# A change to a kernel

A Trainium2 kernel in Tile for eight cores. Each change is traced through the code before it is run; then its result is given, and at the end why.

## The inputs

From the reference program:

~~~python
kernel_name = 'mk_prb_d1_jaxref_r4_d49618'
~~~

The reference program's inputs, by name, type and shape, before any split over the cores:

~~~text
L0_attn_x: bfloat16 [8, 1024, 256]
L0_attn_W_in: bfloat16 [256, 512]
L0_attn_b_in: bfloat16 [512]
L0_attn_conv_w: bfloat16 [256, 1, 4]
L0_attn_conv_b: bfloat16 [256]
L0_attn_W_bc: bfloat16 [256, 32]
L0_attn_b_bc: bfloat16 [32]
L0_attn_W_dt: bfloat16 [256, 256]
L0_attn_b_dt: bfloat16 [256]
L0_attn_A_log: bfloat16 [256, 16]
L0_attn_D: bfloat16 [256]
L0_attn_W_out: bfloat16 [256, 256]
L0_attn_b_out: bfloat16 [256]
L0_attn_ln_g: bfloat16 [256]
L0_attn_ln_b: bfloat16 [256]
L0_ffn_gate_w: bfloat16 [256, 8]
L0_ffn_w1: bfloat16 [8, 256, 512]
L0_ffn_b1: bfloat16 [8, 512]
L0_ffn_ln1_g: bfloat16 [8, 512]
L0_ffn_ln1_b: bfloat16 [8, 512]
L0_ffn_w2: bfloat16 [8, 512, 256]
L0_ffn_b2: bfloat16 [8, 256]
L0_ffn_ln_g: bfloat16 [256]
L0_ffn_ln_b: bfloat16 [256]
~~~

## The kernel

This version passes the check below.

~~~python
from concourse import bass, mybir
from concourse.masks import make_identity
BF = mybir.dt.bfloat16
F32 = mybir.dt.float32
I32 = mybir.dt.int32
U32 = mybir.dt.uint32
ALU = mybir.AluOpType
ACT = mybir.ActivationFunctionType
AX = mybir.AxisListType
ENG = mybir.EngineType
EPS = 1e-5
NT = 8
NS = 23
BATCHES = [list(range(0, 6)), list(range(6, 12)), list(range(12, 18)), list(range(18, 23))]
LOOK = 12
def input_shard_spec():
    e8 = ("core_a", "core_b", "hbm")
    return {"L0_attn_x": (e8, None, None), "L0_ffn_w1": (e8, None, None), "L0_ffn_w2": (e8, None, None)}
def sync_dep(tc, a, b):
    tc.add_manual_dep(a.ins, b.ins.name, mybir.DependencyInfo(mybir.DependencyClass.Sync, mybir.DependencyReason.DATA), reason="dram rows")
def kernel(tc, ins, outs):
    nc = tc.nc
    V, S, G, T = nc.vector, nc.scalar, nc.gpsimd, nc.tensor
    dma = nc.sync.dma_start
    i_ = lambda n: ins["L0_" + n]
    with (
        tc.sbuf_pool(name="const", bufs=1) as cp,
        tc.sbuf_pool(name="work", bufs=1) as wp,
        tc.psum_pool(name="psum", bufs=1) as pp,
        tc.tile_pool(name="dram", bufs=1, space=bass.MemoryType.DRAM) as dp,
        tc.manual_schedule(engines={ENG.Activation, ENG.PE, ENG.DVE, ENG.Pool}),
    ):
        banks = [pp.tile([128, 512], F32, name=f"bank{i}") for i in range(4)]
        turn = [0]
        def view(b, off, shape, dt):
            n = 1
            for d in shape[1:]:
                n *= d
            cols = n if dt == F32 else n // 2
            a = banks[b][:, off:off + cols]
            if dt != F32:
                a = a.bitcast(dt)
            if len(shape) == 3:
                a = a.rearrange("p (a b) -> p a b", a=shape[1])
            elif len(shape) == 4:
                a = a.rearrange("p (a b c) -> p a b c", a=shape[1], b=shape[2])
            return a
        def pm(shape, dt, name):
            turn[0] += 1
            return view(turn[0] % 4, 0, shape, dt)
        halves = [0]
        def ph2(shape, dt):
            halves[0] += 1
            h = halves[0] % 8
            return view(h // 2, 256 * (h % 2), shape, dt)
        def spin(n):
            for _ in range(n):
                T.matmul(banks[0][:], fill[:, 0:128], fill[:], start=True, stop=True)
        ident = cp.tile([128, 128], BF, name="ident")
        make_identity(nc, ident[:])
        eps_c = cp.tile([128, 1], F32, name="eps_c")
        V.memset(eps_c[:], EPS)
        ones = cp.tile([128, 128], BF, name="ones")
        V.memset(ones[:], 1.0)
        fill = cp.tile([128, 512], BF, name="fill")
        V.memset(fill[:], 0.0)
        spin(13)
        x_sb = cp.tile([128, NT, 256], BF, name="x_sb", tag="x_sb")
        xv = i_("attn_x")[0].rearrange("(k p) d -> p k d", p=128)
        w_in = cp.tile([128, 2, 512], BF, name="w_in")
        dma(out=x_sb[:, 0:2, :], in_=xv[:, 0:2, :])
        dma(out=x_sb[:, 2:4, :], in_=xv[:, 2:4, :])
        cw = cp.tile([128, 2, 4], BF, name="cw")
        dma(out=cw[:], in_=i_("attn_conv_w")[:, 0, :].rearrange("(k p) j -> p k j", p=128))
        dma(out=w_in[:], in_=i_("attn_W_in")[:, :].rearrange("(k p) o -> p k o", p=128))
        a_log = cp.tile([128, 2, 16], BF, name="a_log")
        dma(out=a_log[:], in_=i_("attn_A_log")[:, :].rearrange("(k p) n -> p k n", p=128))
        cv = cp.tile([128, 10], BF, name="cv")
        for nm, a, b in (("attn_b_in", 0, 4), ("attn_conv_b", 4, 6), ("attn_b_dt", 6, 8), ("attn_D", 8, 10)):
            dma(out=cv[:, a:b], in_=i_(nm)[:].rearrange("(k p) -> p k", p=128))
        wraw = cp.tile([128, 4096], BF, name="wraw", tag="wraw")
        w1o = wraw[:, 0:1024].rearrange("p (k h) -> p k h", k=2)
        dma(out=w1o, in_=i_("ffn_w1")[0].rearrange("(k p) h -> p k h", p=128))
        dma(out=x_sb[:, 4:8, :], in_=xv[:, 4:8, :])
        w2o = wraw[:, 1024:2048].rearrange("p (k d) -> p k d", k=4)
        dma(out=w2o, in_=i_("ffn_w2")[0].rearrange("(k p) d -> p k d", p=128))
        w_bc = cp.tile([128, 2, 32], BF, name="w_bc")
        dma(out=w_bc[:], in_=i_("attn_W_bc")[:, :].rearrange("(k p) o -> p k o", p=128))
        w_dt = cp.tile([128, 2, 256], BF, name="w_dt")
        dma(out=w_dt[:], in_=i_("attn_W_dt")[:, :].rearrange("(k p) o -> p k o", p=128))
        gate_w = cp.tile([128, 2, 8], BF, name="gate_w")
        dma(out=gate_w[:], in_=i_("ffn_gate_w")[:, :].rearrange("(k p) o -> p k o", p=128))
        b_bcc = cp.tile([16, 1], BF, name="b_bcc")
        dma(out=b_bcc[:], in_=i_("attn_b_bc")[16:32].unsqueeze(1))
        b_bcr = cp.tile([128, 32], BF, name="b_bcr")
        V.memset(b_bcr[:], 0.0)
        dma(out=b_bcr[0:1, :], in_=i_("attn_b_bc")[:].unsqueeze(0))
        pid = nc.sync.partition_id()
        gown = cp.tile([128, 512], BF, name="gown")
        dma(out=gown[:], in_=i_("ffn_ln1_g")[bass.ds(pid, 1), :].rearrange("o h -> (o h)").partition_broadcast(128))
        b1row = cp.tile([128, 512], BF, name="b1row")
        dma(out=b1row[:], in_=i_("ffn_b1")[bass.ds(pid, 1), :].rearrange("o h -> (o h)").partition_broadcast(128))
        b1col = cp.tile([128, 4], BF, name="b1col")
        dma(out=b1col[:], in_=i_("ffn_b1")[bass.ds(pid, 1), :].rearrange("o (j p) -> p (o j)", p=128))
        zt = cp.tile([128, 256], BF, name="zt")
        V.memset(zt[:], 0.0)
        xs_d = dp.tile([NS * 128, 256], BF, name="xs_d")
        ys_d = dp.tile([NS * 128, 256], BF, name="ys_d")
        dma(out=xs_d[:, :].rearrange("(j p) d -> p j d", p=128), in_=zt[:].unsqueeze(1).to_broadcast([128, NS, 256]))
        b1_d = dp.tile([8, 2, 512], BF, name="b1_d")
        b1e = cp.tile([8, 512], BF, name="b1e")
        dma(out=b1e[:], in_=i_("ffn_b1")[:, :])
        g1e = cp.tile([8, 512], BF, name="g1e")
        dma(out=g1e[:], in_=i_("ffn_ln1_g")[:, :])
        l1e = cp.tile([8, 512], BF, name="l1e")
        dma(out=l1e[:], in_=i_("ffn_ln1_b")[:, :])
        dma(out=b1_d[:, 1, :], in_=l1e[:])
        brow = [cp.tile([128, 512], BF, name=f"brow{q}") for q in range(3)]
        for t in brow:
            G.memset(t[:], 0.0)
        b2e = cp.tile([128, 256], BF, name="b2e")
        V.memset(b2e[:], 0.0)
        b_outr = cp.tile([128, 256], BF, name="b_outr")
        V.memset(b_outr[:], 0.0)
        cwf = cp.tile([128, 2, 4], F32, name="cwf")
        G.tensor_copy(cwf[:], cw[:])
        dconv = cp.tile([128, 2, 4, 128], BF, name="dconv")
        for h in range(2):
            for j in range(4):
                G.tensor_scalar(dconv[:, h, j, :], ident[:], cwf[:, h, j:j + 1], None, op0=ALU.mult)
        cvf = cp.tile([128, 10], F32, name="cvf")
        G.tensor_copy(cvf[:], cv[:])
        b_in, conv_b, b_dt, dvec = cvf[:, 0:4], cvf[:, 4:6], cvf[:, 6:8], cvf[:, 8:10]
        b_bccf = cp.tile([16, 1], F32, name="b_bccf")
        G.tensor_copy(b_bccf[:], b_bcc[:])
        xs = cp.tile([128, 2, 1027], BF, name="xs", tag="xs")
        V.memset(xs[:, :, 0:3], 0.0)
        mhalf = cp.tile([128, 8], F32, name="mhalf")
        V.memset(mhalf[:], -0.5)
        e2s = [cp.tile([128, 128], BF, name=f"e2_{i}") for i in range(6)]
        for e2 in e2s:
            V.memset(e2[:], 0.0)
            V.memset(e2[:, 0:1], 1.0)
        mv = cp.tile([128, NT, 2], F32, name="mv")
        xn = cp.tile([128, NT, 256], BF, name="xn")
        xnT = cp.tile([128, 2, 1024], BF, name="xnT", tag="xnT")
        rstd0 = cp.tile([128, NT], F32, name="rstd0")
        sts = {}
        def ln_stats(k):
            sts[k] = wp.tile([128, 6], F32, name="st", bufs=4)
            V.bn_stats(sts[k][:], x_sb[:, k, :])
        def ln_aggr(k):
            V.bn_aggr(mv[:, k, :], sts[k][:])
        def ln_sqrt(c):
            S.activation(rstd0[:, c * 4:c * 4 + 4], mv[:, c * 4:c * 4 + 4, 1], ACT.Sqrt, bias=eps_c[:])
        def ln_pow(c):
            r = rstd0[:, c * 4:c * 4 + 4]
            G.tensor_scalar(r, mv[:, c * 4:c * 4 + 4, 1], EPS, None, op0=ALU.add)
            G.tensor_tensor(r, r, mhalf[:, 0:4], op=ALU.pow)
        def ln_apply(c):
            for k in range(c * 4, c * 4 + 4):
                V.tensor_scalar(xn[:, k, :], x_sb[:, k, :], mv[:, k, 0:1], rstd0[:, k:k + 1], op0=ALU.subtract, op1=ALU.mult)
        def x_trans(c, kp, act):
            pt = pm([128, 2, 2, 128], BF, "pt")
            for kk in range(2):
                k = c * 4 + kp * 2 + kk
                for h in range(2):
                    T.transpose(pt[:, h, kk, :], xn[:, k, h * 128:(h + 1) * 128], ident[:])
            k0 = c * 4 + kp * 2
            o, p = xnT[:, :, k0 * 128:(k0 + 2) * 128], pt[:].rearrange("p h k t -> p h (k t)")
            S.activation(o, p, ACT.Identity) if act else V.tensor_copy(o, p)
        CS = [slice(0, 512), slice(512, 1024)]
        gate = cp.tile([128, 2, 1024], BF, name="gate")
        xc = cp.tile([128, 2, 1024], BF, name="xc")
        dt = cp.tile([128, 2, 1024], BF, name="dt")
        u = cp.tile([128, 2, 1024], BF, name="u", tag="u")
        uT = cp.tile([128, NT, 256], BF, name="uT")
        btok = cp.tile([128, NT, 16], F32, name="btok")
        cT = cp.tile([16, 1024], BF, name="cT")
        c_d = dp.tile([16, 1024], BF, name="c_d")
        cbc = {}
        def in_proj(c, o):
            p = pm([128, 512], F32, "pin")
            for k in range(2):
                T.matmul(p[:], w_in[:, k, o * 128:(o + 1) * 128], xnT[:, k, CS[c]], start=k == 0, stop=k == 1)
            return p
        def ssm_in(c, h, act):
            p = in_proj(c, h)
            o = xs[:, h, 3 + c * 512:3 + (c + 1) * 512]
            if act:
                S.activation(o, p[:], ACT.Identity, bias=b_in[:, h:h + 1])
            else:
                V.tensor_scalar(o, p[:], b_in[:, h:h + 1], None, op0=ALU.add)
        def conv(c, h):
            p = pm([128, 512], F32, "pcv")
            for j in range(4):
                T.matmul(p[:], dconv[:, h, j, :], xs[:, h, c * 512 + j:c * 512 + j + 512], start=j == 0, stop=j == 3)
            S.activation(xc[:, h, CS[c]], p[:], ACT.Silu, bias=conv_b[:, h:h + 1])
        def gate_in(c, o):
            p = in_proj(c, 2 + o)
            S.activation(gate[:, o, CS[c]], p[:], ACT.Silu, bias=b_in[:, 2 + o:3 + o])
        def c_proj(c, act):
            sl = CS[c]
            p = pm([128, 512], F32, "pct")
            for k in range(2):
                T.matmul(p[:16, :], w_bc[:, k, 16:32], xc[:, k, sl], start=k == 0, stop=k == 1)
            if act:
                S.activation(cT[:, sl], p[:16, :], ACT.Identity, bias=b_bccf[:, 0:1])
            else:
                V.tensor_scalar(cT[:, sl], p[:16, :], b_bccf[:, 0:1], None, op0=ALU.add)
            dma(out=c_d[:, sl], in_=cT[:, sl])
        def c_bcast(c, q):
            t = wp.tile([128, 4, 512], BF, name="cbc", bufs=4)
            dma(out=t[:], in_=c_d[q * 4:q * 4 + 4, CS[c]].partition_broadcast(128))
            cbc[c, q] = t
        def b_proj(c):
            pb = pm([128, 4, 16], F32, "pb")
            for k in range(4):
                tk = slice(c * 512 + k * 128, c * 512 + (k + 1) * 128)
                for kk in range(2):
                    T.matmul(pb[:, k, :], xc[:, kk, tk], w_bc[:, kk, 0:16], start=kk == 0, stop=False)
                T.matmul(pb[:, k, :], ones[:], b_bcr[:, 0:16], start=False, stop=True)
            V.tensor_copy(btok[:, c * 4:c * 4 + 4, :], pb[:])
        def dt_proj(c, h):
            sl = CS[c]
            p = pm([128, 512], F32, "pdt")
            for k in range(2):
                T.matmul(p[:], w_dt[:, k, h * 128:(h + 1) * 128], xc[:, k, sl], start=k == 0, stop=k == 1)
            S.activation(dt[:, h, sl], p[:], ACT.Softplus, bias=b_dt[:, h:h + 1])
        def u_mul(c, h):
            V.tensor_tensor(u[:, h, CS[c]], dt[:, h, CS[c]], xc[:, h, CS[c]], op=ALU.mult)
        def u_trans(c, kp, act):
            pt = pm([128, 2, 2, 128], BF, "ptu")
            for h in range(2):
                for kk in range(2):
                    k = c * 4 + kp * 2 + kk
                    T.transpose(pt[:, kk, h, :], u[:, h, k * 128:(k + 1) * 128], ident[:])
            k0 = c * 4 + kp * 2
            o, p = uT[:, k0:k0 + 2, :], pt[:].rearrange("p k h t -> p k (h t)")
            S.activation(o, p, ACT.Identity) if act else V.tensor_copy(o, p)
        lst = cp.tile([128, 128], BF, name="lst")
        iota8 = cp.tile([128, 8], F32, name="iota8")
        iotas = cp.tile([1, NS], F32, name="iotas")
        dD = cp.tile([128, 2, 128], BF, name="dD")
        def consts():
            G.affine_select(out=lst[:], in_=ones[:], compare_op=ALU.is_gt, fill=0.0, base=0, pattern=[[1, 128]], channel_multiplier=-1)
            G.iota(iota8[:], [[1, 8]], base=0, channel_multiplier=0, allow_small_or_imprecise_dtypes=True)
            G.iota(iotas[:], [[1, NS]], base=0, channel_multiplier=0, allow_small_or_imprecise_dtypes=True)
        w_out = cp.tile([128, 2, 256], BF, name="w_out")
        def bcast(name, n):
            t = cp.tile([128, n], BF, name="bc_" + name)
            dma(out=t[:], in_=i_(name)[:].partition_broadcast(128))
            return t
        late = {}
        def late_loads():
            dma(out=b2e[:8, :], in_=i_("ffn_b2")[:, :])
            dma(out=w_out[:], in_=i_("attn_W_out")[:, :].rearrange("(k p) o -> p k o", p=128))
            dma(out=b_outr[0:1, :], in_=i_("attn_b_out")[:].unsqueeze(0))
            for n in ("attn_ln_g", "attn_ln_b", "ffn_ln_g", "ffn_ln_b"):
                late[n] = bcast(n, 256)
        def expert_biases():
            b1s = cp.tile([8, 2], F32, name="b1s")
            b2s = b1s
            V.tensor_reduce(b1s[:, 0:1], b1e[:], axis=AX.X, op=ALU.add)
            V.tensor_scalar(b1s[:, 0:1], b1s[:, 0:1], 1.0 / 512, None, op0=ALU.mult)
            V.tensor_scalar(b1e[:], b1e[:], b1s[:, 0:1], None, op0=ALU.subtract)
            V.tensor_reduce(b2s[:, 1:2], b2e[:8], axis=AX.X, op=ALU.add)
            V.tensor_scalar(b2s[:, 1:2], b2s[:, 1:2], 1.0 / 256, None, op0=ALU.mult)
            V.tensor_scalar(b2e[:8], b2e[:8], b2s[:, 1:2], None, op0=ALU.subtract)
            V.tensor_tensor(g1e[:], g1e[:], b1e[:], op=ALU.mult)
            dma(out=b1_d[:, 0, :], in_=g1e[:])
        def out_weights():
            wos = cp.tile([128, 2], F32, name="wos")
            V.tensor_reduce(wos[:], w_out[:], axis=AX.X, op=ALU.add)
            V.tensor_scalar(wos[:], wos[:], 1.0 / 256, None, op0=ALU.mult)
            for k in range(2):
                V.tensor_scalar(w_out[:, k, :], w_out[:, k, :], wos[:, k:k + 1], None, op0=ALU.subtract)
            bos = cp.tile([1, 1], F32, name="bos")
            V.tensor_reduce(bos[:], b_outr[0:1, :], axis=AX.X, op=ALU.add)
            V.tensor_scalar(bos[:], bos[:], 1.0 / 256, None, op0=ALU.mult)
            V.tensor_scalar(b_outr[0:1, :], b_outr[0:1, :], bos[:, 0:1], None, op0=ALU.subtract)
        xb = x_sb
        def residual():
            beb = cp.tile([128, 256], BF, name="beb")
            V.tensor_tensor(beb[:], late["attn_ln_b"][:], late["ffn_ln_b"][:], op=ALU.add)
            V.tensor_tensor(xb[:], x_sb[:], beb[:].unsqueeze(1).to_broadcast([128, NT, 256]), op=ALU.add)
        m8 = cp.tile([128, NT, 8], F32, name="m8")
        ix = cp.tile([128, NT, 8], U32, name="ix")
        ixf = cp.tile([128, NT, 2], F32, name="ixf")
        oh = cp.tile([128, NT * 2, 8], F32, name="oh")
        ohv = oh[:].rearrange("p (k s) e -> p k s e", s=2)
        mask = cp.tile([128, 9, 8], BF, name="mask")
        mf = mask[:].rearrange("p k e -> p (k e)")
        cum = cp.tile([128, 9, 8], F32, name="cum")
        pr = cp.tile([128, NT, 2, 8], F32, name="pr")
        pos = cp.tile([128, NT, 2], U32, name="pos")
        eti = cp.tile([1, NS], I32, name="eti")
        wts = cp.tile([128, NT, 2], F32, name="wts")
        combb = cp.tile([128, NT, 8], BF, name="combb")
        combT = cp.tile([128, NT, 128], BF, name="combT")
        def route_top():
            V.memset(mask[:, 8, :], 0.0)
            for k in range(NT):
                V.max(m8[:, k, :], lg[:, k, :])
            for k in range(NT):
                V.max_index(ix[:, k, :], m8[:, k, :], lg[:, k, :])
        def route_mask():
            V.tensor_copy(ixf[:], ix[:, :, 0:2])
            V.tensor_tensor(oh[:], iota8[:].unsqueeze(1).to_broadcast([128, NT * 2, 8]), ixf[:].rearrange("p k s -> p (k s)").unsqueeze(2).to_broadcast([128, NT * 2, 8]), op=ALU.is_equal)
            V.tensor_tensor(mask[:, 0:8, :], ohv[:, :, 0, :], ohv[:, :, 1, :], op=ALU.add)
        def route_count():
            pc = pm([128, 9, 8], F32, "pc")
            pcf = pc[:].rearrange("p k e -> p (k e)")
            T.matmul(pcf, lst[:], mf, start=True, stop=False, skip_group_check=True)
            for s in range(1, 9):
                T.matmul(pcf[:, s * 8:72], ones[:], mf[:, 0:72 - s * 8], start=False, stop=s == 8, skip_group_check=True)
            V.tensor_copy(cum[:], pc[:])
        def route_pos():
            ti = cp.tile([128, 8], I32, name="ti")
            V.tensor_scalar(ti[:], cum[:, 8, :], 127.0, None, op0=ALU.add)
            V.tensor_scalar(ti[:], ti[:], 7, None, op0=ALU.logical_shift_right)
            tf = cp.tile([128, 8], F32, name="tf")
            V.tensor_copy(tf[:], ti[:])
            one8 = cp.tile([128, 8], F32, name="one8")
            V.memset(one8[:], 1.0)
            tinc = cp.tile([128, 8], F32, name="tinc")
            V.tensor_tensor_scan(tinc[:], one8[:], tf[:], 0.0, op0=ALU.mult, op1=ALU.add)
            base = cp.tile([128, 8], F32, name="base")
            V.tensor_tensor(base[:], tinc[:], tf[:], op=ALU.subtract)
            V.tensor_scalar(base[:], base[:], 128.0, None, op0=ALU.mult)
            V.tensor_tensor(cum[:, 0:8, :], cum[:, 0:8, :], base[:].unsqueeze(1).to_broadcast([128, 8, 8]), op=ALU.add)
            V.tensor_tensor(pr[:], ohv, cum[:, 0:8, :].unsqueeze(2).to_broadcast([128, 8, 2, 8]), op=ALU.mult)
            posf = cp.tile([128, NT, 2], F32, name="posf")
            V.tensor_reduce(posf[:], pr[:], axis=AX.X, op=ALU.add)
            V.tensor_copy(pos[:], posf[:])
            late["tinc"] = tinc
        def route_tiles():
            cmp = cp.tile([1, NS, 8], F32, name="cmp")
            V.tensor_tensor(cmp[:], late["tinc"][0:1, :].unsqueeze(1).to_broadcast([1, NS, 8]), iotas[:].unsqueeze(2).to_broadcast([1, NS, 8]), op=ALU.is_le)
            etf = cp.tile([1, NS], F32, name="etf")
            V.tensor_reduce(etf[:], cmp[:], axis=AX.X, op=ALU.add)
            V.tensor_scalar(eti[:], etf[:], 7.0, None, op0=ALU.min)
        def route_w1():
            V.tensor_tensor(wts[:, :, 1], m8[:, :, 1], m8[:, :, 0], op=ALU.subtract)
            S.activation(wts[:, :, 1], wts[:, :, 1], ACT.Exp)
        def route_w2():
            V.tensor_scalar(wts[:, :, 0], wts[:, :, 1], 1.0, None, op0=ALU.add)
            V.reciprocal(wts[:, :, 0], wts[:, :, 0])
            V.tensor_tensor(wts[:, :, 1], wts[:, :, 1], wts[:, :, 0], op=ALU.mult)
            V.tensor_tensor(pr[:], ohv, wts[:].unsqueeze(3).to_broadcast([128, NT, 2, 8]), op=ALU.mult)
            V.tensor_tensor(combb[:], pr[:, :, 0, :], pr[:, :, 1, :], op=ALU.add)
            V.memset(combT[:], 0.0)
        def route_comb():
            ptc = pm([128, NT, 128], BF, "ptc")
            for k in range(NT):
                T.transpose(ptc[:8, k, :], combb[:, k, :], ident[:])
            S.activation(combT[:8], ptc[:8], ACT.Identity)
        scat = []
        def scatter(k):
            for s in range(2):
                ii = G.indirect_dma_start(out=xs_d[:, :], out_offset=bass.IndirectOffsetOnAxis(ap=pos[:, k, s:s + 1], axis=0), in_=xn[:, k, :], in_offset=None)
                if scat:
                    tc.declare_no_dep(ii.ins, group="scat", reason="rows are distinct")
                tc.add_to_no_dep_group("scat", ii.ins)
                scat.append(ii)
        xg = []
        def load_slots(b):
            tl = BATCHES[b]
            t = cp.tile([128, len(tl), 258], BF, name=f"xg{b}")
            G.memset(t[:, :, 256:257], 1.0)
            ld = dma(out=t[:, :, 0:256], in_=xs_d[tl[0] * 128:(tl[-1] + 1) * 128, :].rearrange("(j p) d -> p j d", p=128))
            for sc in scat:
                sync_dep(tc, ld, sc)
            xg.append(t)
        pay = cp.tile([128, 516 + 2048], BF, name="pay", tag="pay")
        mview = pay[:, 0:516].rearrange("p (k d) -> p k d", k=2)
        w1g = pay[:, 516:1540].rearrange("p (k h) -> p k h", k=2)
        w2c = pay[:, 1540:2564].rearrange("p (k d) -> p k d", k=4)
        w1c = wraw[:, 2048:3072].rearrange("p (k h) -> p k h", k=2)
        w1T = wraw[:, 3072:4096].rearrange("p (j d) -> p j d", j=4)
        rs = cp.tile([128, 8], F32, name="rs")
        b1cc = cp.tile([128, 4], BF, name="b1cc")
        sqj = wp.tile([128, 512], BF, name="sqj", bufs=1)
        def w1_sums():
            for k in range(2):
                S.activation(sqj[:], w1o[:, k, :], ACT.Identity, scale=1.0 / 512, accum_out=rs[:, k:k + 1])
        def w2_sums():
            for k in range(4):
                S.activation(sqj[:, 0:256], w2o[:, k, :], ACT.Identity, scale=1.0 / 256, accum_out=rs[:, 2 + k:3 + k])
        def b1_sums():
            S.activation(sqj[:], b1row[:], ACT.Identity, scale=-1.0 / 512, accum_out=rs[:, 6:7])
            S.activation(sqj[:], b1row[:], ACT.Square, bias=rs[:, 6:7], accum_out=rs[:, 7:8])
        def w1_centre():
            for k in range(2):
                V.tensor_scalar(w1c[:, k, :], w1o[:, k, :], rs[:, k:k + 1], None, op0=ALU.subtract)
        def w_fold():
            for k in range(2):
                V.tensor_tensor(w1g[:, k, :], w1c[:, k, :], gown[:], op=ALU.mult)
            for k in range(4):
                V.tensor_scalar(w2c[:, k, :], w2o[:, k, :], rs[:, 2 + k:3 + k], None, op0=ALU.subtract)
        def m_trans():
            V.tensor_scalar(b1cc[:], b1col[:], rs[:, 6:7], None, op0=ALU.add)
            V.memset(mview[:, :, 257:258], 0.0)
            V.tensor_scalar(mview[:, 0, 257:258], rs[:, 7:8], 1.0 / (512 * 128), None, op0=ALU.mult)
            pt = pm([128, 4, 256], BF, "pwt")
            for j in range(4):
                for k in range(2):
                    T.transpose(pt[:, j, k * 128:(k + 1) * 128], w1c[:, k, j * 128:(j + 1) * 128], ident[:])
            S.activation(w1T, pt[:], ACT.Identity)
        def m_mul():
            for k in range(2):
                p = pm([128, 256], F32, "pM")
                pv = pm([128, 2], F32, "pv")
                for j in range(4):
                    T.matmul(p[:], w1T[:, j, k * 128:(k + 1) * 128], w1T[:, j, :], start=j == 0, stop=j == 3)
                for j in range(4):
                    T.matmul(pv[:, 0:1], w1T[:, j, k * 128:(k + 1) * 128], b1cc[:, j:j + 1], start=j == 0, stop=j == 3)
                S.activation(mview[:, k, 0:256], p[:], ACT.Identity, scale=1.0 / 512)
                S.activation(mview[:, k, 256:257], pv[:, 0:1], ACT.Identity, scale=2.0 / 512)
        pg_ = {}
        def gating():
            pg = pm([128, NT, 8], F32, "pg")
            for k in range(NT):
                for kk in range(2):
                    T.matmul(pg[:, k, :], xnT[:, kk, k * 128:(k + 1) * 128], gate_w[:, kk, :], start=kk == 0, stop=kk == 1)
            pg_[0] = pg
        lg = cp.tile([128, NT, 8], F32, name="lg")
        aneg = cp.tile([128, 2, 16], F32, name="aneg")
        junk = cp.tile([128, 1], F32, name="junk")
        S.activation(aneg[:], a_log[:], ACT.Exp)
        for k in range(4):
            ln_stats(k)
        for k in range(4):
            ln_aggr(k)
        ln_sqrt(0)
        S.activation(junk[:], eps_c[:], ACT.Silu)
        V.reciprocal(rstd0[:, 0:4], rstd0[:, 0:4])
        ln_apply(0)
        x_trans(0, 0, False)
        x_trans(0, 1, True)
        spin(2)
        w1_sums()
        V.tensor_scalar(aneg[:], aneg[:], -1.0, None, op0=ALU.mult)
        ln_stats(4)
        ssm_in(0, 0, False)
        ssm_in(0, 1, True)
        spin(1)
        w2_sums()
        for k in range(5, 8):
            ln_stats(k)
        for k in range(4, 8):
            ln_aggr(k)
        ln_pow(1)
        conv(0, 0)
        conv(0, 1)
        w1_centre()
        ln_apply(1)
        w_fold()
        spin(1)
        dt_proj(0, 0)
        dt_proj(0, 1)
        c_proj(0, False)
        c_bcast(0, 0)
        b_proj(0)
        x_trans(1, 0, False)
        u_mul(0, 0)
        u_mul(0, 1)
        u_trans(0, 0, False)
        x_trans(1, 1, False)
        u_trans(0, 1, False)
        consts()
        WC = ((0, 516), (516, 2564))
        walls = [dp.tile([8, 128, b - a], BF, name=f"wall{q}") for q, (a, b) in enumerate(WC)]
        gather = tc.collective(replica_groups=[list(range(8))], shared_outs=[w[:] for w in walls], sems=2)
        def w_gather(q, cc):
            cc.remote_dma_broadcast_einops(walls[q][:], pay[:, WC[q][0]:WC[q][1]], remote_sem=cc.sems[q], repeat="R p f -> S R p f")
            cc.wait_inc(cc.sems[q], 16, acquire=[walls[q][:]])
        state = {}
        def st_l1(i):
            e = nc.sync.value_load(eti[0:1, i:i + 1], min_val=0, max_val=7)
            t = wp.tile([128, 516], BF, name="wm", bufs=4)
            dma(out=t[:], in_=walls[0][bass.ds(e, 1), :, :].rearrange("o p f -> p (o f)"))
            state["e", i], state["wm", i] = e, t
        def st_l2(i):
            e = state["e", i]
            t = wp.tile([128, 2048], BF, name="wgt", bufs=4)
            dma(out=t[:], in_=walls[1][bass.ds(e, 1), :, :].rearrange("o p f -> p (o f)"))
            dma(out=brow[i % 3][0:2, :], in_=b1_d[bass.ds(e, 1), :, :].rearrange("o r h -> r (o h)"))
            state["wg", i] = t
        def st_a1(i):
            b, j = i // 6, i % 6
            if j == 0:
                state["ss", b] = wp.tile([128, 6], F32, name="ss", bufs=2)
            x = xg[b][:, j, :]
            pt = view(1, 384, [128, 2, 128], BF)
            for k in range(2):
                T.transpose(pt[:, k, :], x[:, k * 128:(k + 1) * 128], ident[:])
            xt = wp.tile([128, 2, 128], BF, name="xt", bufs=3)
            S.activation(xt[:], pt[:], ACT.Identity)
            state["xt", i] = xt
        def st_a2(i):
            b, j = i // 6, i % 6
            wm, xt = state["wm", i], state["xt", i]
            ph = view(0, 0, [128, 257], F32)
            for k in range(2):
                T.matmul(ph[:], xt[:, k, :], wm[:, k * 258:k * 258 + 257], start=k == 0, stop=False)
            T.matmul(ph[:, 256:257], ones[:], wm[:, 257:258], start=False, stop=True)
            state["ph", i] = ph
        def st_a3(i):
            b, j = i // 6, i % 6
            ph = state["ph", i]
            sq = wp.tile([128, 257], BF, name="sq", bufs=1)
            V.scalar_tensor_tensor(sq[:], ph[:], 1.0, xg[b][:, j, 0:257], op0=ALU.mult, op1=ALU.mult, accum_out=state["ss", b][:, j:j + 1])
        def st_r(b, q):
            lo, hi = 3 * q, min(3 * q + 3, len(BATCHES[b]))
            if q == 0:
                state["t", b] = wp.tile([128, 6], F32, name="mt", bufs=2)
                state["r", b] = wp.tile([128, 6], F32, name="mr", bufs=2)
            t, r = state["t", b], state["r", b]
            G.tensor_scalar(t[:, lo:hi], state["ss", b][:, lo:hi], EPS, None, op0=ALU.add)
            G.tensor_tensor(r[:, lo:hi], t[:, lo:hi], mhalf[:, lo:hi], op=ALU.pow)
            for j in range(lo, hi):
                G.tensor_tensor(e2s[j][:, 1:2], t[:, j:j + 1], r[:, j:j + 1], op=ALU.mult)
        def st_b(i):
            b, j = i // 6, i % 6
            dg = wp.tile([128, 128], BF, name="dg", bufs=2)
            V.tensor_scalar(dg[:], ident[:], state["r", b][:, j:j + 1], None, op0=ALU.mult)
            x = xg[b][:, j, :]
            px = view(1, 0, [128, 3, 128], F32)
            for k in range(2):
                T.matmul(px[:, k, :], x[:, k * 128:(k + 1) * 128], dg[:], start=True, stop=True)
            T.matmul(px[:, 2, :], e2s[j][:], dg[:], start=True, stop=True)
            xst = wp.tile([128, 3, 128], BF, name="xst", bufs=6)
            S.activation(xst[:], px[:], ACT.Identity)
            state["xst", i] = xst
        def st_c1(i):
            wg, xst = state["wg", i], state["xst", i]
            pt = view(2, 0, [128, 4, 128], F32)
            for j in range(4):
                hj = slice(j * 128, (j + 1) * 128)
                for k in range(2):
                    T.matmul(pt[:, j, :], wg[:, k * 512 + j * 128:k * 512 + (j + 1) * 128], xst[:, k, :], start=k == 0, stop=False)
                T.matmul(pt[:, j, :], brow[i % 3][:, hj], xst[:, 2, :], start=False, stop=True)
            gl = wp.tile([128, 4, 128], BF, name="gl", bufs=2)
            S.activation(gl[:], pt[:], ACT.Gelu)
            state["gl", i] = gl
        def st_c2(i):
            wg, gl = state["wg", i], state["gl", i]
            py_ = view(3, 0, [128, 256], F32)
            for j in range(4):
                T.matmul(py_[:], gl[:, j, :], wg[:, 1024 + j * 256:1024 + (j + 1) * 256], start=j == 0, stop=j == 3)
            state["py", i] = py_
        def st_c3(i):
            ye = wp.tile([128, 256], BF, name="ye", bufs=3)
            S.activation(ye[:], state["py", i][:], ACT.Identity)
            dma(out=ys_d[i * 128:(i + 1) * 128, :], in_=ye[:])
        ob = cp.tile([128, NT, 256], BF, name="ob", tag="pay")
        def norm1(p):
            sq = wp.tile([128, 256], BF, name="sqn", bufs=2)
            ss = wp.tile([128, 1], F32, name="ssn", bufs=4)
            S.activation(sq[:], p[:], ACT.Square, scale=1.0 / 16, accum_out=ss[:])
            t = wp.tile([128, 1], F32, name="tn", bufs=4)
            r = wp.tile([128, 1], F32, name="rn", bufs=4)
            G.tensor_scalar(t[:], ss[:], EPS, None, op0=ALU.add)
            G.tensor_tensor(r[:], t[:], mhalf[:, 0:1], op=ALU.pow)
            return r
        def norm2(p, r, gb, k, out):
            o = wp.tile([128, 256], BF, name="o", bufs=2)
            V.scalar_tensor_tensor(o[:], p[:], r[:], gb[:], op0=ALU.mult, op1=ALU.mult)
            V.tensor_tensor(out[:, k, :], xb[:, k, :], o[:], op=ALU.add)
        def moe_get(k):
            yg_ = []
            for s in range(2):
                t = wp.tile([128, 256], BF, name="yge", bufs=6)
                G.indirect_dma_start(out=t[:], out_offset=None, in_=ys_d[:, :], in_offset=bass.IndirectOffsetOnAxis(ap=pos[:, k, s:s + 1], axis=0))
                yg_.append(t)
            state["yg", k] = yg_
        def moe_mm(k):
            p = ph2([128, 256], F32)
            T.matmul(p[:], combT[:, k, :], b2e[:], start=True, stop=False)
            T.matmul(p[:], ident[:], xn[:, k, :], start=False, stop=False)
            for s in range(2):
                dg = wp.tile([128, 128], BF, name="dgw", bufs=3)
                V.tensor_scalar(dg[:], ident[:], wts[:, k, s:s + 1], None, op0=ALU.mult)
                T.matmul(p[:], dg[:], state["yg", k][s][:], start=False, stop=s == 1)
            state["mo", k] = (p, norm1(p))
        def moe_fin(k, out):
            p, r = state["mo", k]
            norm2(p, r, late["ffn_ln_g"], k, out)
        def mam_mm(k):
            tk = slice(k * 128, (k + 1) * 128)
            p = ph2([128, 256], F32)
            for h in range(2):
                T.matmul(p[:], yg[:, h, tk], w_out[:, h, :], start=h == 0, stop=False)
            T.matmul(p[:], ones[:], b_outr[:], start=False, stop=False)
            T.matmul(p[:], ident[:], xn[:, k, :], start=False, stop=True)
            state["ma", k] = (p, norm1(p))
        def mam_fin(k, out):
            p, r = state["ma", k]
            norm2(p, r, late["attn_ln_g"], k, out)
        steps = [(c, h, n) for c in range(2) for n in range(16) for h in range(2)]
        hend = cp.tile([128, 2, 16], F32, name="hend")
        yg = cp.tile([128, 2, 1024], BF, name="yg", tag="xnT")
        bd, dAs, pys, pbs, hss, hcs = {}, {}, {}, {}, {}, {}
        plan = {}
        def at(j, f, *a):
            plan.setdefault(j, []).append((f, a))
        def do_exp(j):
            c, h, n = steps[j]
            dA = wp.tile([128, 512], BF, name="dA", bufs=LOOK + 2)
            S.activation(dA[:], dt[:, h, CS[c]], ACT.Exp, scale=aneg[:, h, n:n + 1])
            dAs[j] = dA
        def do_bd(c, n):
            t = wp.tile([128, 4, 128], BF, name="bdiag", bufs=5)
            G.affine_select(out=t[:], in_=btok[:, c * 4:c * 4 + 4, n:n + 1].to_broadcast([128, 4, 128]), compare_op=ALU.is_equal, fill=0.0, base=0, pattern=[[0, 4], [-1, 128]], channel_multiplier=1)
            bd[c, n] = t
        def do_b(j):
            c, h, n = steps[j]
            p = pp.tile([128, 512], F32, name="bps", bufs=2)
            for k in range(4):
                T.matmul(p[:, k * 128:(k + 1) * 128], uT[:, c * 4 + k, h * 128:(h + 1) * 128], bd[c, n][:, k, :], start=True, stop=True)
            pbs[j] = p
        def do_scan(j):
            c, h, n = steps[j]
            hs = wp.tile([128, 512], BF, name="hs", bufs=6)
            V.tensor_tensor_scan(hs[:], dAs[j][:], pbs[j][:], 0.0 if c == 0 else hend[:, h, n:n + 1], op0=ALU.mult, op1=ALU.add)
            hss[j] = hs
        def do_c(j):
            c, h, n = steps[j]
            hc = wp.tile([128, 512], BF, name="hc", bufs=4)
            eng = V if j in DVEC else G
            eng.tensor_tensor(hc[:], hss[j][:], cbc[c, n // 4][:, n % 4, :], op=ALU.mult)
            hcs[j] = hc
            if c == 0:
                G.tensor_copy(hend[:, h, n:n + 1], hss[j][:, 511:512])
        def do_y(j):
            c, h, n = steps[j]
            if n == 0:
                pys[c, h] = pp.tile([128, 512], F32, name="y", bufs=2)
                T.matmul(pys[c, h][:], dD[:, h, :], xc[:, h, CS[c]], start=True, stop=False)
            py = pys[c, h]
            T.matmul(py[:], ident[:], hcs[j][:], start=False, stop=n == 15)
            if n == 15:
                V.tensor_tensor(yg[:, h, CS[c]], py[:], gate[:, h, CS[c]], op=ALU.mult)
        DVEC = set(range(0, 11)) | set(range(49, 64))
        at(0, gating)
        at(0, lambda: V.tensor_copy(lg[:], pg_[0][:]))
        at(0, route_top)
        at(0, route_mask)
        at(0, route_count)
        at(0, route_pos)
        at(2, b1_sums)
        at(3, m_trans)
        at(5, m_mul)
        at(3, late_loads)
        for k in range(8):
            at(2 + (k * 3) // 4, scatter, k)
        at(9, lambda: [load_slots(b) for b in range(4)])
        at(4, route_tiles)
        at(2, c_bcast, 0, 1)
        at(4, c_bcast, 0, 2)
        at(5, c_bcast, 0, 3)
        at(4, ssm_in, 1, 0, True)
        at(5, ssm_in, 1, 1, True)
        at(6, conv, 1, 0)
        at(6, conv, 1, 1)
        at(7, gate_in, 0, 0)
        at(7, gate_in, 0, 1)
        at(8, gate_in, 1, 0)
        at(8, gate_in, 1, 1)
        at(8, dt_proj, 1, 0)
        at(8, dt_proj, 1, 1)
        at(9, c_proj, 1, True)
        at(9, b_proj, 1)
        at(9, u_mul, 1, 0)
        at(9, u_mul, 1, 1)
        at(10, u_trans, 1, 0, True)
        at(10, u_trans, 1, 1, True)
        at(10, expert_biases)
        at(33, out_weights)
        at(34, residual)
        at(35, route_w1)
        at(36, route_w2)
        at(48, route_comb)
        for q in range(4):
            at(18 + 3 * q, c_bcast, 1, q)
        WIN = {5, 6, 7, 8}
        for b, tl in enumerate(BATCHES):
            s0 = 12 + 9 * b
            for q, i in enumerate(tl):
                at(s0 + q - 2, st_l1, i)
                at(s0 + q + 5, st_l2, i)
                at(s0 + q, st_a1, i)
                at(s0 + 1 + q, st_a2, i)
                at(s0 + 2 + q, st_a3, i)
                at(s0 + 6 + q // 3 * 2 + q % 3 // 2, st_b, i)
                at(s0 + 7 + q, st_c1, i)
                at(s0 + 8 + q, st_c2, i)
                at(s0 + 8 + q, st_c3, i)
            at(s0 + 5, st_r, b, 0)
            at(s0 + 1 + len(tl), st_r, b, 1)
            WIN |= set(range(s0 + 7, s0 + 7 + len(tl)))
        early = [st_a3]
        order = [st_a3, st_c2, st_c3, st_a2, st_r, st_b, st_a1, 0, 0, 0, st_c1]
        for k in range(4):
            at(50 + k // 2, mam_mm, k)
            at(51 + k // 2, mam_fin, k, xb)
        for k in range(NT):
            a = 52 + k
            at(a, moe_get, k)
            at(a + 3, moe_mm, k)
            at(a + 4, moe_fin, k, ob if k < 4 else xb)
        for n in range(2):
            do_bd(0, n)
        def d_diag():
            for h in range(2):
                G.tensor_scalar(dD[:, h, :], ident[:], dvec[:, h:h + 1], None, op0=ALU.mult)
        at(0, d_diag)
        opened = {}
        def open_gather():
            opened["g"] = gather.__enter__()
        def close_gather():
            gather.__exit__(None, None, None)
        at(1, open_gather)
        at(2, lambda: w_gather(1, opened["g"]))
        at(6, lambda: w_gather(0, opened["g"]))
        at(6, close_gather)
        every = []
        def open_send():
            every.extend(cp.tile([128, 8, 512], BF, name=f"every{q}", tag="wraw" if q == 0 else f"every{q}") for q in range(4))
            opened["s"] = tc.collective(replica_groups=[list(range(8))], shared_outs=[t[:] for t in every], sems=4)
            opened["f"] = opened["s"].__enter__()
        def send(q):
            opened["f"].remote_dma_broadcast_einops(every[q][:], ob[:, 2 * q:2 * q + 2, :].rearrange("p k d -> p (k d)"), remote_sem=opened["f"].sems[q], repeat="R p f -> S p R f")
            opened["f"].wait_inc(opened["f"].sems[q], 16, acquire=[every[q][:]])
            for k in range(2):
                t0 = (2 * q + k) * 128
                dma(out=outs[0][:, t0:t0 + 128, :].rearrange("r p d -> p r d"), in_=every[q][:, :, k * 256:(k + 1) * 256])
        at(56, open_send)
        at(60, send, 0)
        at(62, send, 1)
        ne = 0
        while ne < 3:
            do_exp(ne)
            ne += 1
        do_b(0)
        for j in range(64 + 6):
            lim = 0
            while j < 64 and ne < 64 and (ne <= j + 1 or (ne < j + LOOK and lim < (4 if j > 10 else 2) and j not in WIN)):
                do_exp(ne)
                ne += 1
                lim += 1
            todo = sorted(plan.get(j, ()), key=lambda fa: order.index(fa[0]) if fa[0] in order else 9)
            for f, a in todo:
                if f in early:
                    f(*a)
            if j + 1 < 64:
                do_b(j + 1)
            if j < 64:
                do_scan(j)
            if 2 <= j < 66:
                do_c(j - 2)
            nb = j // 2 + 2
            if j % 2 == 0 and nb < 32:
                do_bd(nb // 16, nb % 16)
            if 4 <= j < 68:
                do_y(j - 4)
            for f, a in todo:
                if f not in early:
                    f(*a)
        for j in range(64 + 6, 80):
            for f, a in plan.get(j, ()):
                f(*a)
        for k in range(4, 8):
            mam_mm(k)
            if k > 4:
                mam_fin(k - 1, ob)
                if k == 6:
                    send(2)
        mam_fin(7, ob)
        send(3)
        opened["s"].__exit__(None, None, None)
~~~

## The check

Each version is built for the chip and then run in the instruction-level simulator with its race detector on. The run must end, and the outputs must be finite and agree with the reference within bounds. A version can fail by a data race, a semaphore race, a deadlock, NaN or inf, wrong values, a read of memory that it has not written, or a refusal by the build. The simulator fills memory that was never written with NaN and refuses most reads of bytes that still belong to an earlier tile. Tile gives a tile its slot at its first write; tiles of one tag take their slots in the order in which the code first writes them, while other ready work may be reordered; a deadlock over slots is found when the kernel is built.

## Change 1, to the kernel above

~~~diff
--- before.py
+++ after.py
@@ -28,7 +28,7 @@
         tc.sbuf_pool(name="work", bufs=1) as wp,
         tc.psum_pool(name="psum", bufs=1) as pp,
         tc.tile_pool(name="dram", bufs=1, space=bass.MemoryType.DRAM) as dp,
-        tc.manual_schedule(engines={ENG.Activation, ENG.PE, ENG.DVE, ENG.Pool}),
+        tc.manual_schedule(engines={ENG.Activation, ENG.PE, ENG.DVE, ENG.Pool, ENG.SP}),
     ):
         banks = [pp.tile([128, 512], F32, name=f"bank{i}") for i in range(4)]
         turn = [0]
@@ -478,7 +478,7 @@
         state = {}
         def st_l1(i):
             e = nc.sync.value_load(eti[0:1, i:i + 1], min_val=0, max_val=7)
-            t = wp.tile([128, 516], BF, name="wm", bufs=4)
+            t = wp.tile([128, 516], BF, name="wm", bufs=6)
             dma(out=t[:], in_=walls[0][bass.ds(e, 1), :, :].rearrange("o p f -> p (o f)"))
             state["e", i], state["wm", i] = e, t
         def st_l2(i):
@@ -553,7 +553,7 @@
         def st_c3(i):
             ye = wp.tile([128, 256], BF, name="ye", bufs=3)
             S.activation(ye[:], state["py", i][:], ACT.Identity)
-            dma(out=ys_d[i * 128:(i + 1) * 128, :], in_=ye[:])
+            nc.scalar.dma_start(out=ys_d[i * 128:(i + 1) * 128, :], in_=ye[:])
         ob = cp.tile([128, NT, 256], BF, name="ob", tag="pay")
         def norm1(p):
             sq = wp.tile([128, 256], BF, name="sqn", bufs=2)
@@ -683,12 +683,12 @@
         at(36, route_w2)
         at(48, route_comb)
         for q in range(4):
-            at(18 + 3 * q, c_bcast, 1, q)
+            at((18, 22, 30, 38)[q], c_bcast, 1, q)
         WIN = {5, 6, 7, 8}
         for b, tl in enumerate(BATCHES):
             s0 = 12 + 9 * b
             for q, i in enumerate(tl):
-                at(s0 + q - 2, st_l1, i)
+                at(s0 + q - (2 if b == 0 else 4), st_l1, i)
                 at(s0 + q + 5, st_l2, i)
                 at(s0 + q, st_a1, i)
                 at(s0 + 1 + q, st_a2, i)
@@ -701,7 +701,7 @@
             at(s0 + 1 + len(tl), st_r, b, 1)
             WIN |= set(range(s0 + 7, s0 + 7 + len(tl)))
         early = [st_a3]
-        order = [st_a3, st_c2, st_c3, st_a2, st_r, st_b, st_a1, 0, 0, 0, st_c1]
+        order = [st_a3, st_l1, st_a2, st_r, st_b, st_a1, st_c2, st_c3, st_l2, 0, st_c1]
         for k in range(4):
             at(50 + k // 2, mam_mm, k)
             at(51 + k // 2, mam_fin, k, xb)
@@ -721,10 +721,10 @@
             opened["g"] = gather.__enter__()
         def close_gather():
             gather.__exit__(None, None, None)
-        at(1, open_gather)
-        at(2, lambda: w_gather(1, opened["g"]))
+        at(5, open_gather)
+        at(10, lambda: w_gather(1, opened["g"]))
         at(6, lambda: w_gather(0, opened["g"]))
-        at(6, close_gather)
+        at(10, close_gather)
         every = []
         def open_send():
             every.extend(cp.tile([128, 8, 512], BF, name=f"every{q}", tag="wraw" if q == 0 else f"every{q}") for q in range(4))
~~~

### Trace

1. The diff, in order.
   - `manual_schedule` gains `ENG.SP`, so SP's loads and `value_load`s keep code order.
   - `wm` goes from 4 to 6 slots of 1056 bytes, adding 2112 bytes per partition.
   - The `ys_d` store in `st_c3` moves from the sync queue to `nc.scalar.dma_start`.
   - `c_bcast(1, q)` moves from trips 18, 21, 24, 27 to 18, 22, 30, 38 (tag `cbc`, 4 slots).
   - `st_l1` moves from `s0+q-2` to `s0+q-4` for batches 1 to 3.
   - `order` puts `st_l1` second, moves `st_c2`/`st_c3` after `st_a1`, and gives `st_l2` key 8.
   - The gather opens at trip 5 instead of 1, sends part 1 at trip 10 instead of 2, and closes at 10 instead of 6.

2. SP in code order. Data dependencies alone point from earlier code to later code. A cycle needs a slot: a tile's first write would have to come, in code, before the last reader of the tile that held its slot. The rotating tiles written from SP are `cbc`, `wm` and `wgt`; the others loaded there are single tiles.

3. `cbc`: does `c_bcast(1, q)` come before the last reader of `cbc(0, q)`? `do_c(j - 2)` reads `cbc[c, n // 4]`, with step number 2n+h for c=0.
   - The last steps for q = 0..3 are 7, 15, 23, 31, so the reads are written at trips 9, 17, 25, 33.
   - The new loads are at 18, 22, 30, 38, all later. The old trips 24 and 27 would have come before the reads at 25 and 33.
   - First use of `cbc(1, q)` is step 32+8q, at trips 34, 42, 50, 58, after each load.
   - The source `c_d[:, 512:1024]` is written by `c_proj(1)` at trip 9.

   The slot question closes on these numbers.

4. `wm`: the only reader is `st_a2` at `s0+1+q`.
   - Tiles 0 to 5 load at trips 10 to 15 into six fresh slots.
   - Tile 6 loads at 21-4=17 into the slot of tile 0, read at 13. Tile 11 loads at 22, and tile 5 was read at 18.
   - Tile 12 loads at 26; tile 6 was read at 22. Tile 18 loads at 35; tile 12 was read at 31. Tile 22 loads at 39; tile 16 was read at 30+1+4=35.

   Each reuse has its reader earlier in code.

5. `wgt`: `st_l2` is at `s0+q+5`, and the last reader `st_c2` at `s0+q+8`. Tile i takes the slot of i-4, read at `s0+q+4` inside a batch. Tile 6 loads at 26, while tile 2 was read at 22. For `brow[i % 3]`, the load of tile i+3 at `s0+q+8` follows `st_c1(i)` at `s0+q+7`. Tile 0 loads at 17, its `st_c1` is at 19. No reversal.

6. Registers: `e` lives from `st_l1` to `st_l2`. At trip 21-4=17, tile 6 is loaded while tiles 0 to 5 still await their `st_l2` at 17 to 22, so seven are live. The first batch already had six. The printed lines show no register limit that seven breaks.

7. `value_load` reads `eti`, written by `route_tiles` at trip 4; the first load is at 10. The SP loads from `xs_d` at trip 9 follow the scatters, the last of which is at 2+21//4=7, and carry `sync_dep` on each. `expert_biases` stores `b1_d` at 10, before `st_l2(0)` at 17.

8. Gather: is `walls[0]` read before it is filled? At trip 5 `open_gather` is appended after `m_mul`; at 6 `w_gather(0)` sends `pay[:, 0:516]`, written by `m_trans` (3) and `m_mul` (5), and waits for 16 on `sems[0]` with `acquire=[walls[0][:]]`. `st_l1(0)` sorts first among trip 10's ordinary entries, so it comes while the collective is open but after that acquire. The final output stores in `send` read `every[q]` in the same position, after `wait_inc` and before exit. The acquire is what orders the read.

9. Part 1: `w1g` and `w2c` are written by `w_fold` in the preamble. At trip 10 `w_gather(1)` precedes `close_gather` in insertion order, both at key 9. `walls[1]` is first read at 17. The two parts use `sems[0]` and `sems[1]`, so no increment of one can meet the other's wait. Across cores, each send precedes the matching wait in code, and neither send needs the other core's later part; no cross-core cycle appears.

10. The tag `pay` passes to `ob`, first written by `moe_fin(0, ob)` at trip 56. The moved send reads `pay` at 10, still far ahead. `every0` takes the `wraw` slot at 56, after the readers of `w1T` at trip 5.

11. `nc.scalar.dma_start` of `ye`: ACT is a legal issuer of a plain copy; the Trainium skill's DMA page makes SP and ACT both hardware-descriptor issuers and requires a completion wait before dependent access. `ye` is written by ACT's own activation just before, and Tile's dependency on the tile supplies the semaphore. The activation three tiles later waits for the store's slot release. Stores are at trips up to 51; `moe_get(0)` reads `ys_d` at 52, with the DRAM tile tracked. Nothing the store awaits comes later in ACT's order.

12. New order and PSUM: `ph` in bank 0 is written by `st_a2` and read by `st_a3` early in the next trip, ahead of the next `st_a2`. `px` and the transposes of `st_a1` in bank 1 are each copied out in the function that fills them. `py` in bank 3 is filled by `st_c2` and copied by `st_c3` in the same trip, with only one tile per trip. `st_c2(i)` at key 6 still precedes `st_c1(i+1)` at key 10, so `gl` with 2 slots holds. `st_r` at `s0+5` still precedes `st_b` at `s0+6`; `st_r(b, 1)` at `s0+7` precedes q=3 at `s0+8`. At trip 47 of batch 3, `st_b` for q=4 follows `st_r` at 45. `route_comb` at 48 and `mam_mm` at 50 stay at key 9, with no bank's unread result pending except those of their own `ph2` halves.

13. Space: growth is 2112 bytes. The large tiles (three `every`, four `wgt`, four `cbc`, fourteen `dA`, eight 4 KiB activations, `xg` at 11868 bytes) leave roughly 20 KiB below the 208 KiB the Trainium skill's SBUF page gives.

14. Weighing. No slot reversal was found under the fixed SP order; the moved `c_bcast` trips and six `wm` slots put each load after the read that frees its slot. The riskiest new access is `st_l1(0)` reading `walls[0]` inside the open collective, closed by `wait_inc(... acquire=[walls[q][:]])` at trip 6. What remains is the unprinted behaviour of the collective's own instructions under an ordered SP. The forecast is a pass.

Verdict before the run: it passes the check (chance of passing: 79 in 100).

### Result

The version passed the check.

## Why change 1 passed

A near version deadlocked:

~~~text
concourse.bass_interp.DeadlockException: Deadlock detected!
Tile cbc_1577 (needed by I-1578, InstDMACopy from kernel.py::214) is waiting for a slot of tag 'cbc' (without tag= or offset=, a tile's tag is its name) of pool 'work' (bufs=4); all of that tag's slots are held by cbc_1127, cbc_1288, cbc_1429, cbc_666.
Tile hc_1859 (needed by I-1860, InstTensorTensor from kernel.py::632) is waiting for a slot of tag 'hc' (without tag= or offset=, a tile's tag is its name) of pool 'work' (bufs=4); all of that tag's slots are held by hc_1641, hc_1701, hc_1761, hc_1816.
If the tiles on a line above must be live at the same time, raise bufs= for their tag or give some of them another tag.
[cut]
~~~

From that version to this one:

~~~diff
--- before.py
+++ after.py
@@ -684,5 +684,5 @@
         at(48, route_comb)
         for q in range(4):
-            at(18 + 3 * q, c_bcast, 1, q)
+            at((18, 22, 30, 38)[q], c_bcast, 1, q)
         WIN = {5, 6, 7, 8}
         for b, tl in enumerate(BATCHES):
~~~

Under `ENG.SP` the sync queue keeps code order, so a load waiting for a slot blocks all later loads. The line that decides is `at((18, 22, 30, 38)[q], c_bcast, 1, q)`. Tag `cbc` has four slots; the c=0 quarters are last read by `do_c(j - 2)` at trips 9, 17, 25 and 33, so each new load comes after the read that frees its slot.

The near version, with `18 + 3 * q`, loads at 18, 21, 24 and 27. Its message shows `cbc_1577` waiting with four `cbc` tiles held. By order and id spacing, `cbc_1577` is likely quarter 3 of c=1, and `cbc_666` quarter 3 of c=0. SP then stops at trip 27, so `st_l2(8)` at 28 never issues and PE stops in `st_c1(8)` at 30. The `do_y` matmuls behind it never free `hc`; `hc_1859`, likely step 31, cannot be written at trip 33. That multiply is the last reader of the old quarter, which closes the cycle.

The load at 24 came before its read at 25 and still got through, so inversion alone is not enough. The rule comes from the task's slot statement, the printed schedule and the message. The build found the cycle, so no program reached a chip.

The trace in hindsight. Step 3 decided it, naming the trips 24 and 27 that the near version used; only 27 likely closed the cycle. Two steps are false. Step 8: "waits for 16 on `sems[0]`": `wait_inc` executes nothing by default; later accesses of `walls[0]` wait, which its last sentence does use. Step 13: "roughly 20 KiB below": the printed tiles sum to about 200 KiB, so about 8 KiB under 208. The pass settles, for build and simulator, the register doubt in step 6 and the collective doubt in step 14. Those rested on unprinted builder behaviour. Whether fewer `wm` slots would do is not run.

To carry over. When a DMA queue is put under manual order, compare each rotating tile's load trip with the last read of the slot it takes. Where the load comes first, follow whether that read needs a later load on the same queue.
